# A change to a kernel

A Trainium2 kernel in raw Bass. Each change is traced through the code before it is run; then its result is given, and at the end why.

## The inputs

The reference program's inputs, by name, type and shape:

~~~text
x: float32 [16, 128, 128]
ctx_1024: float32 [16, 128, 128]
L0_xattn_Wq: float32 [16, 128, 64]
L0_xattn_Wk: float32 [16, 128, 64]
L0_xattn_Wv: float32 [16, 128, 64]
L0_xattn_Wo: float32 [1024, 128]
L0_ffn_w_gate: float32 [352, 128]
L0_ffn_w_up: float32 [352, 128]
L0_ffn_w_down: float32 [128, 352]
L1_xattn_Wq: float32 [128, 1024]
L1_xattn_Wk: float32 [128, 1024]
L1_xattn_Wv: float32 [128, 1024]
L1_xattn_Wk_ip: float32 [128, 1024]
L1_xattn_Wv_ip: float32 [128, 1024]
L1_xattn_Wo: float32 [1024, 128]
L1_xattn_bo: float32 [128]
L1_ffn_rw1: float32 [128, 512]
L1_ffn_rb1: float32 [512]
L1_ffn_rw2: float32 [512, 8]
L1_ffn_rb2: float32 [8]
L1_ffn_w1: float32 [8, 128, 512]
L1_ffn_b1: float32 [8, 512]
L1_ffn_w2: float32 [8, 512, 128]
L1_ffn_b2: float32 [8, 128]
~~~

## The kernel

This version passes the check below. Parts that the changes do not touch are left out, as marked.

~~~python
import math
from contextlib import ExitStack
import concourse.bass as bass
from concourse import mybir
ALU = mybir.AluOpType
ACT = mybir.ActivationFunctionType
AX_X = mybir.AxisListType.X
F32 = mybir.dt.float32
F32R = mybir.dt.float32r
I32 = mybir.dt.int32
U32 = mybir.dt.uint32
P = 128
B, S, D = 16, 128, 128
H, HD = 16, 64
INNER = H * HD
PAIR = 2
GROUPS = B // PAIR
HB = 4
BLOCKS = H // HB
STEPS = BLOCKS * 2
TILES = HB * HD // P
TEXT = 77
FF = 352
FT = [(0, 128), (128, 128), (256, FF - 256)]
QB = 16
# ... lines 26 to 38 left out
def build_program(nc, x, ctx_in, L0_Wq, L0_Wk, L0_Wv, L0_Wo, w_gate, w_up, w_down,
# ... lines 40 to 42 left out
    def sem(name):
        return keep.enter_context(nc.semaphore(name))
    def sbuf(name, shape, dt=F32, mem=None):
        return (mem or keep).enter_context(nc.sbuf_tensor(name, shape, dt))
    def psum_banks(names, mem):
        return [mem.enter_context(nc.psum_tensor(n, [P, 512], F32)) for n in names]
    with keep:
# ... lines 50 to 65 left out
        mem = ExitStack()
# ... lines 67 to 69 left out
        causal = sbuf("causal", [P, S], F32, mem)
# ... lines 71 to 76 left out
        mem = ExitStack()
# ... lines 78 to 88 left out
        mem = ExitStack()
# ... lines 90 to 99 left out
        dnT = sbuf("dnT", [P, len(FT), D], F32, mem)
        over = ExitStack()
        fw_raw = sbuf("fw_raw", [P, 2, len(FT), P], F32, over)
        dw_raw = sbuf("dw_raw", [P, FF], F32, over)
        over.close()
        silu_h = sbuf("silu_h", [P, PAIR, FF], F32, mem)
        hqT = sbuf("hqT", [P, PAIR, len(FT), S], F32, mem)
        mem.close()
        w2_sb = sbuf("w2_sb", [P, E, KT_HID, D], F32)
        ffn_rest = sbuf("ffn_rest", [P, FFN_REST])
        gatesT = big_raw[0:E, 0:B * S].rearrange("e (b s) -> e b s", b=B)
        gates_dram = nc.dram_tensor("gates_scratch", (E, B, S), F32, kind="Internal").ap()
        mem = ExitStack()
        rstd = sbuf("rstd", [P, B], F32, mem)
        stats = sbuf("stats", [P, B, 6], F32, mem)
        mean_var = sbuf("mean_var", [P, B, 2], F32, mem)
        w_raw = [sbuf(f"w_raw{i}", [P, INNER], F32, mem) for i in range(3)]
        ctx_sb = sbuf("ctx_sb", [P, B, D], F32, mem)
        xn_sb = [sbuf(f"xn_sb{i}", [P, QUAD, D], F32, mem) for i in range(2)]
        mem.close()
        mem = ExitStack()
        QT = [sbuf(f"QT{i}", [P, TILES, PAIR, S], F32, mem) for i in range(2)]
        KT = [sbuf(f"KT{i}", [P, TILES, PAIR, S], F32, mem) for i in range(2)]
        V = [sbuf(f"V{i}", [P, PAIR, HB * HD], F32, mem) for i in range(2)]
        scores = [sbuf(f"scores{i}", [P, HB, S], F32, mem) for i in range(4)]
        probs = [sbuf(f"probs{i}", [P, HB, S], F32, mem) for i in range(2)]
        probsT = [sbuf(f"probsT{i}", [P, HB, S], F32, mem) for i in range(4)]
        headsT = sbuf("headsT", [P, PAIR, TILES, S], F32, mem)
        st_hi = [sbuf(f"st_hi{i}", [P, PAIR, S], F32R, mem) for i in range(2)]
        st_lo = [sbuf(f"st_lo{i}", [P, PAIR, S], F32R, mem) for i in range(2)]
        neg_max = sbuf("neg_max", [P, 4, 2, HB], F32, mem)
        sums = sbuf("sums", [P, 4, 2, HB], F32, mem)
        rsums = sbuf("rsums", [P, 4, 2, HB], F32, mem)
        mem.close()
        mem = ExitStack()
        hid_hi = [sbuf(f"hid_hi{i}", [P, QUAD, S], F32R, mem) for i in range(KT_HID)]
        hid_lo = [sbuf(f"hid_lo{i}", [P, QUAD, S], F32R, mem) for i in range(KT_HID)]
        gate_bc = sbuf("gate_bc", [P, E, QUAD, S], F32, mem)
        gated = big_raw[:, B * S:B * S + QUAD * S]
        gatesT_q = big_raw[0:E, B * S + QUAD * S:B * S + 2 * QUAD * S]
        accT = sbuf("accT", [P, QUAD, S], F32, mem)
        logits = sbuf("logits", [P, B, E], F32, mem)
        top_val = sbuf("top_val", [P, B, E], F32, mem)
        top_idx = sbuf("top_idx", [P, B, E], U32, mem)
        idx_f = sbuf("idx_f", [P, B, TOPK], F32, mem)
        gate_p = sbuf("gate_p", [P, 4, B], F32, mem)
        pick = sbuf("pick", [P, TOPK, B, E], F32, mem)
        gates = sbuf("gates", [P, B, E], F32, mem)
        mem.close()
        mem = ExitStack()
        pn = psum_banks([f"pn{i}" for i in range(8)], mem)
        mem.close()
        mem = ExitStack()
        ps_scores = psum_banks(["ps_s0", "ps_s1"], mem)
        ps_proj = psum_banks(["ps_j0", "ps_j1"], mem)
        ps_pT, ps_heads = psum_banks(["ps_t", "ps_h"], mem)
        pf = psum_banks(["pf0", "pf1"], mem)
        mem.close()
        mem = ExitStack()
        pm_h = psum_banks(["pm_h0", "pm_h1"], mem)
        pm_y = psum_banks(["pm_y0", "pm_y1"], mem)
        pm_b, pm_l = psum_banks(["pm_b", "pm_l"], mem)
        pm_y += psum_banks(["pm_y2", "pm_y3"], mem)
        mem.close()
        s_x = [sem(f"x_loaded{q}") for q in range(QUADS)]
        s_ctx = [sem(f"ctx_loaded{q}") for q in range(QUADS)]
        s_w0 = [sem(f"w0_loaded{i}") for i in range(3)]
        s_big1 = sem("l1_raw_loaded")
        s_small = sem("small_loaded")
        s_wo0 = sem("l0_wo_loaded")
        s_const = sem("constants")
        s_split0_hi = sem("l0_hi_ready")
        s_split0_lo = sem("l0_lo_ready")
        s_ctxp = sem("ctx_transposed")
        s_ctx_hi = sem("ctx_hi_ready")
        s_ctx_lo = sem("ctx_lo_ready")
        s_split1 = sem("l1_split")
        s_fz = sem("ffn_pad_zeroed")
        s_fw = [sem(f"ffn_w_loaded{i}") for i in range(3)]
        s_bigm = sem("moe_raw_loaded")
        s_w2 = sem("w2_loaded")
        s_splitm = sem("moe_split")
        s_out = sem("out_stored")
        s_bc = [sem(f"gates_of_expert_loaded{e}") for e in range(E)]
        class Chain:
            def __init__(self, eng, name):
                self.eng, self.sem, self.n = eng, sem(name), 0
            def rebase(self, n):
                self.n = n
            def mark(self, ins):
                ins.then_inc(self.sem, 1)
                self.n = self.n + 1
            def need(self):
                self.eng.wait_ge(self.sem, self.n)
            def link(self, ins):
                ins.then_inc(self.sem, 1)
                self.n = self.n + 1
                self.eng.wait_ge(self.sem, self.n)
        def wait_pos(eng, s, n):
            if not isinstance(n, int) or n > 0:
                eng.wait_ge(s, n)
        SS = {k: sem(k) for k in
              ("scores_ready", "masked", "shifted", "exp_ready", "sums_ready", "probs_ready", "pT_ready",
               "pT_copied", "heads_ready", "heads_copied", "out_ready", "x_updated", "q_ready", "k_ready",
               "v_ready", "q_copied", "k_copied", "v_copied", "ctx_staged", "max_ready", "sum_ready",
               "w_quant", "wT_ready", "w_hi", "w_lo", "centerA", "msA", "rstdA", "xq", "tA", "hiA", "loA", "gate",
               "tanh", "gate_read", "up", "h", "hq", "hT", "hT_copied", "down", "x_ffn", "centerC", "msC", "rstdC", "xnC",
               "tC", "hiC", "loC", "centerD", "msD", "rstdD", "xnD", "tD", "hiD", "loD")}
        NG = 2 * GROUPS
        SEGS = [[(0, S)], [(0, TEXT), (TEXT, S)]]
        def l1w(name):
            cols = slice(L1_W[name], L1_W[name] + INNER)
# ... lines 212 to 247 left out
        def trunk_tensor(pe):
            def project_q(m, g, hb, lay):
                wait_pos(pe, SS["k_copied"], m)
                bank = ps_proj[(3 * hb + 1) % 2]
                for t in range(TILES):
                    cols = slice((hb * TILES + t) * P, (hb * TILES + t + 1) * P)
                    ins = three_pass(pe, bank[:, t * 256:(t + 1) * 256], WQ[lay], cols,
                                     xnT_hi[:, bass.ds(g * PAIR, PAIR), :], xnT_lo[:, bass.ds(g * PAIR, PAIR), :])
                ins.then_inc(SS["q_ready"], 1)
            def project_k(m, g, hb, lay):
                wait_pos(pe, SS["v_copied"], m - 1)
                bank = ps_proj[(3 * hb) % 2]
                for t in range(TILES):
                    cols = slice((hb * TILES + t) * P, (hb * TILES + t + 1) * P)
                    for (k0, k1), w in zip(SEGS[lay], WK[lay]):
                        ins = three_pass(pe, bank[:, t * 256 + k0 * PAIR:t * 256 + k1 * PAIR], w, cols,
                                         ctxT_hi[:, bass.ds(g, 1), k0:k1, :], ctxT_lo[:, bass.ds(g, 1), k0:k1, :])
                ins.then_inc(SS["k_ready"], 1)
            def project_v(m, G, hb, lay, last):
                if hb == 0:
                    pe.wait_ge(SS["ctx_staged"], G + 1)
                pe.wait_ge(SS["q_copied"], m + 1 + (not last))
                bank = ps_proj[(3 * hb) % 2]
                cols = slice(hb * HB * HD, (hb + 1) * HB * HD)
                for bb in range(PAIR):
                    dst = bank[:, bb * 256:(bb + 1) * 256]
                    n = 0
                    for i, (w_hi, w_lo) in enumerate(WV[lay]):
                        for st, w in ((st_lo, w_hi), (st_hi, w_lo), (st_hi, w_hi)):
                            ins = nc.tensor.matmul(dst, st[i][:, bb, :], w[:, cols], start=(n == 0),
                                                   stop=(n == 3 * len(SEGS[lay]) - 1))
                            n += 1
                ins.then_inc(SS["v_ready"], 1)
            def slot(s, n, a, c, d):
                if s == 2 and c is not None:
# ... lines 283 to 285 left out
                    for b in range(PAIR):
                        for t, (r0, rn) in enumerate(FT):
# ... lines 288 to 292 left out
                    if isinstance(a, int) and a == 0:
                        pe.wait_ge(SS["w_lo"], 2)
                        pe.wait_ge(SS["w_hi"], 3)
                    wait_pos(pe, SS["h"], a)
                    wait_pos(pe, SS["loD"], a - 3)
                    for b in range(PAIR):
                        ins = nc.tensor.transpose(pf[0][:, b * S:(b + 1) * S], fx[:, b, :], ident[:, :])
                    ins.then_inc(SS["tA"], 1)
                if s == 3 and c is not None:
                    pe.wait_ge(SS["hT_copied"], PAIR * (c + 1))
                    for b in range(PAIR):
                        for t, (r0, rn) in enumerate(FT):
                            ins = nc.tensor.matmul(pf[1][:, b * D:(b + 1) * D], hqT[0:rn, b, t, :], dnT[0:rn, t, :],
                                                   start=(t == 0), stop=(t == len(FT) - 1))
                    ins.then_inc(SS["down"], 1)
                if s in (4, 6) and a is not None:
                    i = s // 2 - 2
                    if i == 0:
                        pe.wait_ge(SS["loA"], a + 1)
                        wait_pos(pe, SS["x_ffn"], a)
                    else:
                        pe.wait_ge(SS["gate_read"], a + 1)
                        wait_pos(pe, SS["loC"], a)
                    for b in range(PAIR):
                        dst = pf[b][:, 0:FF]
                        nc.tensor.matmul(dst, fqT_lo[:, b, :], guT_hi[:, i, :], start=True, stop=False)
                        nc.tensor.matmul(dst, fqT_hi[:, b, :], guT_lo[:, i, :], start=False, stop=False)
                        ins = nc.tensor.matmul(dst, fqT_hi[:, b, :], guT_hi[:, i, :], start=False, stop=True)
                    ins.then_inc(SS["gate"] if i == 0 else SS["up"], 1)
                if s == 5 and c is not None:
                    pe.wait_ge(SS["xnC"], c + 1)
                    if a is not None:
                        pe.wait_ge(SS["gate_read"], a + 1)
                    for b in range(PAIR):
                        ins = nc.tensor.transpose(pf[1][:, b * S:(b + 1) * S], fy[:, b, :], ident[:, :])
                    ins.then_inc(SS["tC"], 1)
                if s == 7 and d is not None:
                    pe.wait_ge(SS["xnD"], d + 1)
                    if a is not None:
                        pe.wait_ge(SS["h"], a + 1)
                    wait_pos(pe, SS["loD"], d)
                    for b in range(PAIR):
                        ins = nc.tensor.transpose(pf[0][:, b * S:(b + 1) * S], fz[:, b, :], ident[:, :])
                    ins.then_inc(SS["tD"], 1)
            def step(G, g, s, lay, prev, first=False, last=False, nxt=None, f=None):
                n = G * STEPS + s
                nxt = lay if nxt is None else nxt
                if s < STEPS:
                    hb, par = s // 2, s % 2
                    m = G * BLOCKS + hb
# ... lines 343 to 360 stand in the diff
                    if par == 1:
                        project_v(m, G, hb, lay, last and hb == BLOCKS - 1)
                    elif hb + 1 < BLOCKS:
                        project_q(m + 1, g, hb + 1, lay)
                        project_k(m + 1, g, hb + 1, lay)
                    elif not last:
                        if nxt != lay:
                            pe.wait_ge(s_split1, 2 * GROUPS)
                        if nxt == 1:
                            pe.wait_ge(SS["loC"], 1 if nxt != lay else g + 2)
                        project_q(m + 1, 0 if nxt != lay else g + 1, 0, nxt)
                        project_k(m + 1, 0 if nxt != lay else g + 1, 0, nxt)
                if first:
                    weights_transpose(pe, s)
                if s % STEPS in (0, 3, 5, 6, 7):
                    slot(s % STEPS, **f)
                if (s >= 2 or not first) and s - 2 < STEPS:
                    pe.wait_ge(SS["probs_ready"], n - 1)
                    wait_pos(pe, SS["pT_copied"], n - 2)
                    for j in range(HB):
                        ins = nc.tensor.transpose(ps_pT[:, j * S:(j + 1) * S], probs[s % 2][:, j, :], ident[:, :])
                    ins.then_inc(SS["pT_ready"], 1)
                if s % STEPS == 2:
                    slot(s % STEPS, **f)
                if s % 2 == 0 and (s >= 4 or not first) and s < STEPS + 4:
                    mr = G * BLOCKS + (s - 4) // 2
                    hr = ((s - 4) // 2) % BLOCKS
                    pe.wait_ge(SS["pT_copied"], n - 2)
                    pe.wait_ge(SS["v_copied"], mr + 1)
                    wait_pos(pe, SS["x_updated"], mr)
                    for bb in range(PAIR):
                        for t in range(TILES):
                            for par in range(2):
                                i = t * 2 + par
                                ins = nc.tensor.matmul(
                                    ps_heads[par * HD:(par + 1) * HD, (bb * TILES + t) * S:(bb * TILES + t + 1) * S],
                                    V[hr % 2][:, bb, i * HD:(i + 1) * HD],
                                    probsT[(s - 4 + par) % 4][:, t * PAIR + bb, :], start=True, stop=True)
                    ins.then_inc(SS["heads_ready"], 1)
                if s % 2 == 1 and (s >= 5 or not first) and s < STEPS + 4:
                    mr = G * BLOCKS + (s - 5) // 2
                    hr = ((s - 5) // 2) % BLOCKS
                    lr = prev if s < 5 else lay
                    pe.wait_ge(SS["heads_copied"], mr + 1)
                    if first and s == 5:
                        pe.wait_ge(s_wo0, 16)
                    if isinstance(G, int) and G == GROUPS and s == 5:
                        pe.wait_ge(s_small, 16 * 8)
                    with_bias = hr == 0 and lr == 1
                    if with_bias:
                        nc.tensor.matmul(ps_heads[:, 0:PAIR * D], ones_row[:, :], bo2[:, :, :],
                                         start=True, stop=False, skip_group_check=True)
                    for bb in range(PAIR):
                        for t in range(TILES):
                            ins = nc.tensor.matmul(ps_heads[:, bb * D:(bb + 1) * D], headsT[:, bb, t, :],
                                                   Wo[lr][:, hr * TILES + t, :],
                                                   start=(t == 0 and not with_bias),
                                                   stop=(t == TILES - 1), skip_group_check=True)
                    ins.then_inc(SS["out_ready"], 1)
                if last and s == 1:
                    bias_transpose(pe)
                if STEPS <= s < STEPS + KT_HID:
                    router_tile(pe, 0, s - STEPS)
            project_q(0, 0, 0, 0)
            project_k(0, 0, 0, 0)
            pe.wait_ge(NS["lo"], QUADS)
            pe.wait_ge(s_ctx_lo, QUADS)
            pe.wait_ge(s_split0_lo, 3)
            trunk(pe, step)
            return slot
        def trunk_scalar(act):
            def copy_q(m, hb):
                act.wait_ge(SS["q_ready"], m + 1)
                nc.scalar.activation(QT[hb % 2][:, :, :, :].rearrange("p t b s -> p (t b s)"),
                                     ps_proj[(3 * hb + 1) % 2][:, :], ACT.Copy,
                                     scale=float(HD) ** -0.5).then_inc(SS["q_copied"], 1)
            def copy_k(m, hb):
                act.wait_ge(SS["k_ready"], m + 1)
                nc.scalar.activation(KT[hb % 2][:, :, :, :],
                                     ps_proj[(3 * hb) % 2][:, :].rearrange("p (t s b) -> p t b s", t=TILES, b=PAIR),
                                     ACT.Copy).then_inc(SS["k_copied"], 1)
            def mean_square(g, which, src, name):
                act.wait_ge(SS["center" + name], g + 1)
                wait_pos(act, SS["rstd" + name], 2 * g - 1)
                for b in range(PAIR):
                    ins = nc.scalar.activation(fsq[:, b, :], src[:, b, :], ACT.Square, scale=float(D) ** -0.5,
                                               accum_out=fms[:, which, b:b + 1])
                ins.then_inc(SS["ms" + name], 1)
            def high(g, bank, name):
                act.wait_ge(SS["t" + name], g + 1)
                nc.scalar.activation(xnT_hi[:, bass.ds(g * PAIR, PAIR), :],
# ... lines 452 to 485 left out
            def step(G, g, s, lay, prev, first=False, last=False, nxt=None, f=None):
                n = G * STEPS + s
                if s < STEPS:
                    hb, par = s // 2, s % 2
                    m = G * BLOCKS + hb
                    if par == 0 and (hb + 1 < BLOCKS or not last):
                        copy_q(m + 1, (hb + 1) % BLOCKS)
                early_slot(s % STEPS, **f)
                if s < STEPS:
                    if par == 0 and (hb + 1 < BLOCKS or not last):
                        copy_k(m + 1, (hb + 1) % BLOCKS)
                    if par == 1:
                        act.wait_ge(SS["v_ready"], m + 1)
                        wait_pos(act, SS["heads_ready"], m - 1)
                        nc.scalar.activation(V[hb % 2][:, :, :].rearrange("p b d -> p (b d)"),
                                             ps_proj[(3 * hb) % 2][:, :], ACT.Copy).then_inc(SS["v_copied"], 1)
                    if lay == 0:
                        act.wait_ge(SS["max_ready"], n + 1)
                        for j in range(HB):
                            ins = nc.scalar.activation(scores[s % 4][:, j, :], scores[s % 4][:, j, :], ACT.Exp,
                                                       bias=neg_max[:, s % 4, 0, j:j + 1])
                    else:
                        act.wait_ge(SS["shifted"], g * STEPS + s + 1)
                        ins = nc.scalar.activation(scores[s % 4][:, :, :], scores[s % 4][:, :, :], ACT.Exp)
                    ins.then_inc(SS["exp_ready"], 1)
                if first:
                    weights_high(act, s)
                slot(s % STEPS, **f)
                if (s >= 2 or not first) and s - 2 < STEPS:
                    act.wait_ge(SS["pT_ready"], n - 1)
                    wait_pos(act, SS["heads_ready"], G * BLOCKS + (s - 6) // 2 + 1)
                    nc.scalar.activation(probsT[(s - 2) % 4][:, :, :].rearrange("p h s -> p (h s)"),
                                         ps_pT[:, :], ACT.Copy).then_inc(SS["pT_copied"], 1)
                if s % 2 == 0 and (s >= 4 or not first) and s < STEPS + 4:
                    mr = G * BLOCKS + (s - 4) // 2
                    act.wait_ge(SS["heads_ready"], mr + 1)
                    wait_pos(act, SS["out_ready"], mr)
                    nc.scalar.activation(headsT[:, :, :, :].rearrange("p b t s -> p (b t s)"),
                                         ps_heads[:, :], ACT.Copy).then_inc(SS["heads_copied"], 1)
                if last and s == 1:
                    bias_copy(act)
                if s == STEPS - 1 and last:
                    nc.scalar.preload_act_table(ACT.Silu)
                if STEPS <= s < STEPS + KT_HID:
                    router_silu(act, 0, s - STEPS)
            nc.scalar.preload_act_table(ACT.Exp)
            copy_q(0, 0)
            copy_k(0, 0)
            trunk(act, step)
            early_slot(6, None, None, None, GROUPS - 1)
            return slot
        def trunk_vector(dve):
            chain, count = Chain(dve, "t_chain"), {}
            def update_x(mr, g):
                dve.wait_ge(SS["out_ready"], mr + 1)
                wait_pos(dve, SS["x_updated"], mr)
                xs = x_sb[:, bass.ds(g * PAIR, PAIR), :]
                nc.vector.tensor_tensor(xs, ps_heads[:, 0:PAIR * D].rearrange("p (b d) -> p b d", b=PAIR), xs,
                                        ALU.add).then_inc(SS["x_updated"], 1)
            def over_keys(v, width):
                return v.rearrange("p (h a) -> p h a", a=1).broadcast_to([P, HB, width])
            def bc_d(v):
                return v.rearrange("p (b a) -> p b a", a=1).broadcast_to([P, PAIR, D])
            def bc_q(v):
                return v.rearrange("p (n a) -> p n a", a=1).broadcast_to([P, v.shape[-1], QB])
            def blocks(t, n):
                return t[:, 0:n].rearrange("p (n q) -> p n q", q=QB)
            def q_max(qs, src, n):
                chain.mark(nc.vector.tensor_reduce(qs[:, 2, 0:n // QB], src, AX_X, ALU.max,
                                                   apply_absolute_value=True))
            def q_inverse(qs, n):
                sc, inv, amax = (qs[:, i, 0:n // QB] for i in range(3))
                chain.need()
                chain.mark(nc.vector.tensor_scalar(sc, amax, 1.0 / 6.0, 1e-12, ALU.mult, ALU.max))
                chain.need()
                chain.mark(nc.vector.tensor_scalar(amax, sc, 1.0 + 2.0 ** -23, None, ALU.mult))
                chain.need()
                chain.mark(nc.vector.reciprocal(inv, amax))
            def q_divide(qs, dst, src):
                chain.need()
                chain.mark(nc.vector.tensor_tensor(dst, src, bc_q(qs[:, 1, 0:src.shape[1]]), ALU.mult))
            def q_exponent(xn, n):
                chain.need()
                chain.mark(nc.vector.tensor_scalar(q_c[:, 0:n].bitcast(I32), xn[:, 0:n].bitcast(I32), EXPONENT,
                                                   None, ALU.bitwise_and))
            def q_magic(n):
                chain.need()
                chain.mark(nc.vector.tensor_scalar(q_c[:, 0:n], q_c[:, 0:n], 1.0, MAGIC, ALU.max, ALU.mult))
            def q_round(xn, n):
                chain.need()
                chain.mark(nc.vector.tensor_tensor(xn[:, 0:n], xn[:, 0:n], q_c[:, 0:n], ALU.add))
            def q_back(xn, n):
                chain.need()
                chain.mark(nc.vector.tensor_tensor(xn[:, 0:n], xn[:, 0:n], q_c[:, 0:n], ALU.subtract))
            def q_scaled(qs, dst, src):
                chain.need()
                return nc.vector.tensor_tensor(dst, src, bc_q(qs[:, 0, 0:src.shape[1]]), ALU.mult)
            def quantise_weights(part):
                i, stage = divmod(part, 7)
                if stage == 0:
                    dve.wait_ge(s_fw[i], 16 * (1 if i == 2 else 2))
                if stage == 2 and i > 0:
                    dve.wait_ge(SS["w_quant"], i)
                n = FF if i == 2 else len(FT) * P
                src = dw_raw[:, :] if i == 2 else fw_raw[:, i, :, :].rearrange("p t n -> p (t n)")
                v, qs = src.rearrange("p (n q) -> p n q", q=QB), q_scale[i % 2]
                if stage == 0:
                    q_max(qs, v, n)
                if stage == 1:
                    q_inverse(qs, n)
                if stage == 2:
                    q_divide(qs, v, v)
                if stage == 3:
                    q_exponent(src, n)
                    q_magic(n)
                if stage == 4:
                    q_round(src, n)
                if stage == 5:
                    q_back(src, n)
                if stage == 6:
                    q_scaled(qs, v, v).then_inc(SS["w_quant"], 1)
            def row_sums(which, xs):
                chain.mark(nc.vector.tensor_reduce(fmean[:, which, :], xs, AX_X, ALU.add))
            def center(which, dst, xs, name):
                chain.need()
                nc.vector.scalar_tensor_tensor(out=dst[:, :, :], in0=bc_d(fmean[:, which, :]), scalar=-1.0 / D,
                                               in1=xs, op0=ALU.mult, op1=ALU.add).then_inc(SS["center" + name], 1)
# ... lines 613 to 627 left out
            def slot(s, part, n, a, c, d):
# ... lines 629 to 665 left out
                        q_scaled(q_scale[1], hv, blocks(q_xn, NH)).then_inc(SS["hq"], 1)
                if a is not None and at == (0, 3):
                    dve.wait_ge(SS["hiA"], a + 1)
                    nc.vector.tensor_tensor(fqT_lo[:, :, :],
                                            pf[0][:, 0:PAIR * S].rearrange("p (b s) -> p b s", b=PAIR),
                                            fqT_hi[:, :, :].bitcast(F32), ALU.subtract).then_inc(SS["loA"], 1)
                if c is not None:
                    if at == (3, 2):
                        dve.wait_ge(SS["down"], c + 1)
                        nc.vector.tensor_tensor(x_of(c), pf[1][:, 0:PAIR * D].rearrange("p (b d) -> p b d", b=PAIR),
                                                x_of(c), ALU.add).then_inc(SS["x_ffn"], 1)
                    if at == (3, 3):
                        dve.wait_ge(SS["x_ffn"], c + 1)
                    if at == (4, 0):
                        row_sums(1, x_of(c))
                        center(1, fy, x_of(c), "C")
                    if at == (4, 3):
                        scale_rows(c, 1, fy, "C").then_inc(SS["xnC"], 1)
                    if at == (5, 3):
                        low(c, pf[1], "C")
                if d is not None:
                    if at == (4, 3):
                        dve.wait_ge(SS["x_updated"], (GROUPS + d + 1) * BLOCKS)
                    if at == (5, 1):
                        row_sums(2, x_of(d))
                    if at == (5, 2):
                        center(2, fz, x_of(d), "D")
                    if at == (6, 2):
                        scale_rows(d, 2, fz, "D").then_inc(SS["xnD"], 1)
                    if at == (7, 3):
                        low(d, pf[0], "D")
                if a is not None:
                    if at == (4, 3):
                        dve.wait_ge(SS["tanh"], a + 1)
                        for b in range(PAIR):
                            ins = nc.vector.scalar_tensor_tensor(out=silu_h[:, b, :], in0=silu_h[:, b, :], scalar=1.0,
                                                                 in1=pf[b][:, 0:FF], op0=ALU.add, op1=ALU.mult)
                        ins.then_inc(SS["gate_read"], 1)
                    if at == (6, 3):
                        dve.wait_ge(SS["up"], a + 1)
                        dve.wait_ge(SS["gate_read"], a + 1)
                        for b in range(PAIR):
                            ins = nc.vector.scalar_tensor_tensor(out=silu_h[:, b, :], in0=silu_h[:, b, :], scalar=0.5,
                                                                 in1=pf[b][:, 0:FF], op0=ALU.mult, op1=ALU.mult)
                        ins.then_inc(SS["h"], 1)
                    if at == (6, 3):
                        dve.wait_ge(SS["h"], a + 1)
                    if at == (7, 0):
                        q_max(q_scale[1], hv, NH)
                    if at == (7, 1):
# ... lines 716 to 721 stand in the diff
                    if first and i > 0 and 2 + 3 * s + i < 21:
                        quantise_weights(2 + 3 * s + i)
                    if first and i == 0:
                        weights_low(dve, s)
                    slot(s % STEPS, i, **f)
                if s == 0:
                    if isinstance(G, int) and G == GROUPS + 1:
                        count["before"] = chain.n
                    if not isinstance(G, int) and lay == 1:
                        count["first"], count["round"] = chain.n, chain.n - count["before"]
                        chain.rebase((g - 2) * count["round"] + count["first"])
                    if isinstance(G, int) and G == NG - 3:
                        chain.rebase(count["first"] + (GROUPS - 5) * count["round"])
                if s % 2 == 0 and (s >= 6 or not first) and s < STEPS + 5:
                    if s >= 6:
# ... lines 737 to 757 stand in the diff
                    dve.wait_ge(SS["exp_ready"], n)
                    for i, (k0, k1) in enumerate(SEGS[before]):
# ... lines 760 to 771 stand in the diff
                                         sums[:, p4, 0:len(SEGS[before]), :]).then_inc(SS["sums_ready"], 1)
                part(2)
                part(3)
            setup_vector(dve, quantise_weights)
            trunk(dve, step)
            for s in (5, 6):
                for i in range(4):
                    slot(s, i, None, None, None, GROUPS - 1)
            return slot
        def trunk_gpsimd(pool):
            def stage(G, g, lay):
                for i, (k0, k1) in enumerate(SEGS[lay]):
                    for st, src in ((st_hi, ctxT_hi), (st_lo, ctxT_lo)):
                        ins = nc.gpsimd.tensor_copy(st[i][:, :, k0:k1],
                                                    src[:, bass.ds(g, 1), k0:k1, :].rearrange("p g s b -> p (g b) s"))
                ins.then_inc(SS["ctx_staged"], 1)
            def rstd_of(g, which, name):
                pool.wait_ge(SS["ms" + name], g + 1)
                nc.gpsimd.tensor_tensor(frstd[:, which, :], fms[:, which, :], eps_sb[:, :],
                                        ALU.add).then_inc(SS["rstd" + name], 1)
                pool.wait_ge(SS["rstd" + name], 2 * g + 1)
                nc.gpsimd.tensor_tensor(frstd[:, which, :], frstd[:, which, :], minus_half[:, 0:PAIR],
                                        ALU.pow).then_inc(SS["rstd" + name], 1)
            def slot(s, n, a, c, d):
                if s == 2 and n is not None:
                    rstd_of(n, 0, "A")
                if s == 4 and c is not None:
                    rstd_of(c, 1, "C")
                if s == 6 and d is not None:
                    rstd_of(d, 2, "D")
            def step(G, g, s, lay, prev, first=False, last=False, nxt=None, f=None):
                n = G * STEPS + s
                nxt = lay if nxt is None else nxt
                slot(s % STEPS, **f)
                if (s >= 1 or not first) and s - 1 < STEPS:
                    r = (s - 1) % 4
                    pool.wait_ge(SS["sums_ready"], n)
                    wait_pos(pool, SS["pT_ready"], n - 2)
                    for i, (k0, k1) in enumerate(SEGS[prev if s == 0 else lay]):
                        ins = nc.gpsimd.tensor_tensor(probs[(s - 1) % 2][:, :, k0:k1], scores[r][:, :, k0:k1],
                                                      rsums[:, r, i, :].rearrange("p (h a) -> p h a", a=1)
                                                      .broadcast_to([P, HB, k1 - k0]), ALU.mult)
                    ins.then_inc(SS["probs_ready"], 1)
                if lay == 0:
                    hi, lo, loaded, n_loads, split, per = l1_hi, l1_lo, s_big1, 5, s_split1, L1_COLS // GROUPS
                else:
                    hi, lo, loaded, n_loads, split, per = moe_hi, moe_lo, s_bigm, 2, s_splitm, MOE_COLS // GROUPS
                s_copy, s_low = ((1, 3), (5, 6))[lay]
                if s == s_copy:
                    if isinstance(g, int) and g == 0:
                        pool.wait_ge(loaded, 16 * n_loads)
                        if lay == 1:
# ... lines 824 to 831 left out
                if s == STEPS - 1 and not last:
                    pool.wait_ge(SS["v_ready"], (G + 1) * BLOCKS)
                    if nxt != lay:
# ... lines 835 to 837 left out
                    stage(G + 1, 0 if nxt != lay else g + 1, nxt)
# ... lines 839 to 845 left out
        RH = slice(0, HID)
        def expert_cols(e, k):
            return slice(HID + e * HID + k * P, HID + e * HID + (k + 1) * P)
# ... lines 849 to 857 left out
        def router_tile(pe, q, k):
            if isinstance(q, int) and q == 0:
                pe.wait_ge(s_splitm, 2 * GROUPS)
                pe.wait_ge(SS["shifted"], GROUPS * STEPS)
            wait_pos(pe, MS["r_silu"], q * KT_HID + k - 1)
            three_pass(pe, pm_h[k % 2][:, :], (moe_hi, moe_lo), slice(k * P, (k + 1) * P),
# ... lines 864 to 989 left out
        def moe_vector(dve, slot):
            for q in range(QUADS):
                dve.wait_ge(MS["lg"], (q + 1) * KT_HID)
                lq = logits[:, bass.ds(q * QUAD, QUAD), :]
                nc.vector.tensor_tensor(lq, pm_l[:, 0:QUAD * E].rearrange("p (b e) -> p b e", b=QUAD),
                                        rb2_bc[:, :].rearrange("p (a e) -> p a e", a=1).broadcast_to([P, QUAD, E]),
                                        ALU.add).then_inc(MS["lg_copied"], 1)
# ... lines 997 to 1013 left out
            def gate_values():
                dve.wait_ge(MS["exp"], 1)
                chain.link(nc.vector.tensor_scalar(gate_p[:, 0, :], gate_p[:, 1, :], 1.0, None, ALU.add))
# ... lines 1017 to 1019 left out
                def over_e(v):
                    return v.rearrange("p (b a) -> p b a", a=1).broadcast_to([P, B, E])
                for c in range(TOPK):
                    chain.link(nc.vector.tensor_tensor(
                        pick[:, c, :, :], over_e(idx_f[:, :, c]),
                        iota_e[:, :].rearrange("p (a e) -> p a e", a=1).broadcast_to([P, B, E]), ALU.is_equal))
                    chain.link(nc.vector.tensor_tensor(pick[:, c, :, :], pick[:, c, :, :], over_e(gate_p[:, 2 + c, :]),
                                                       ALU.mult))
                nc.vector.tensor_tensor(gates[:, :, :], pick[:, 0, :, :], pick[:, 1, :, :],
                                        ALU.add).then_inc(MS["gates"], 1)
# ... lines 1030 to 1051 left out
            def add(q, e):
                dve.wait_ge(MS["y_gated"], q * E + e + 1)
                acc = accT[:, :, :].rearrange("p b s -> p (b s)")
                nc.vector.tensor_tensor(acc, acc, gated[:, :], ALU.add).then_inc(MS["y_summed"], 1)
# ... lines 1056 to 1059 left out
            def finish(q):
                dve.wait_ge(MS["out_ready"], q + 1)
                xq = x_sb[:, bass.ds(q * QUAD, QUAD), :]
                nc.vector.tensor_tensor(xq, pm_l[:, :].rearrange("p (b d) -> p b d", b=QUAD), xq,
                                        ALU.add).then_inc(MS["x_final"], 1)
# ... lines 1065 to 1067 left out
            def terms(q, i, first):
                for e in range(E):
                    at = FIRST[e] if first and e in FIRST else (e + 1) * KT_HID - 1 + GATE_LAG
                    if e > 0 and i == at + 1:
                        add(q, e)
# ... lines 1073 to 1105 left out
        def quad(q):
            return slice(q * QUAD, (q + 1) * QUAD)
# ... lines 1108 to 1119 left out
        def weights_transpose(pe, s):
            if s in (2, 4):
                i = s // 2 - 1
                pe.wait_ge(SS["w_quant"], i + 1)
                for t, (r0, rn) in enumerate(FT):
                    ins = nc.tensor.transpose(pf[i][:, r0:r0 + rn], fw_raw[0:rn, i, t, :], ident[0:rn, 0:rn])
                ins.then_inc(SS["wT_ready"], 1)
            if s == 7:
                pe.wait_ge(SS["w_quant"], 3)
                pe.wait_ge(SS["w_lo"], 1)
                for t, (r0, rn) in enumerate(FT):
                    ins = nc.tensor.transpose(pf[0][0:rn, t * P:(t + 1) * P], dw_raw[:, r0:r0 + rn], ident[:, :])
                ins.then_inc(SS["wT_ready"], 1)
        def weights_high(act, s):
# ... lines 1134 to 1137 left out
            if s == 7:
                act.wait_ge(SS["wT_ready"], 3)
                for t, (r0, rn) in enumerate(FT):
# ... lines 1141 to 1163 left out
        def setup_vector(dve, quantise_weights):
            def statistics(q):
# ... lines 1166 to 1174 left out
                nc.vector.tensor_scalar(rstd[:, quad(q)], mean_var[:, quad(q), 1], EPS, None,
                                        ALU.add).then_inc(NS["stats"], 1)
# ... lines 1177 to 1200 left out
            for q, parts in enumerate(((0,), (1,), (2,), ())):
# ... lines 1202 to 1206 left out
        def load_gates(sp, q, e):
            sp.dma_start(gate_bc[:, e:e + 1, :, :],
                         gates_dram[e:e + 1, bass.ds(q * QUAD, QUAD), :].rearrange("(a e) b s -> a e b s", a=1)
                         .broadcast_to([P, 1, QUAD, S])).then_inc(s_bc[e], 16)
# ... lines 1211 to 1214 left out
        block = keep.enter_context(nc.Block())
        @block.sync
        def _(sp):
# ... lines 1218 to 1220 left out
            for i, w in enumerate((w_gate, w_up)):
# ... lines 1222 to 1230 left out
            for i, w in enumerate((L0_Wq, L0_Wk, L0_Wv)):
# ... lines 1232 to 1239 left out
            for bb in range(PAIR):
                sp.dma_start(bo2[:, bb, :], L1_bo.rearrange("(a n) -> a n", a=1)).then_inc(s_small, 16)
            sp.dma_start(rw2_sb[:, :, :], rw2.rearrange("(k p) e -> p k e", p=P)).then_inc(s_small, 16)
            sp.dma_start(rb2_bc[:, :], rb2.rearrange("(a e) -> a e", a=1).broadcast_to([P, E])).then_inc(s_small, 16)
# ... lines 1244 to 1266 left out
        def _(pool):
            nc.gpsimd.memset(ident[:, :], 0.0).then_inc(s_const, 1)
            nc.gpsimd.memset(fw_raw[:, :, 2, :], 0.0).then_inc(s_fz, 1)
            nc.gpsimd.memset(causal[:, :], 0.0)
# ... lines 1271 to 1280 left out
            nc.gpsimd.affine_select(out=causal[:, :], in_=causal[:, :], compare_op=ALU.is_ge, fill=NEG,
# ... lines 1282 to 1327 left out
~~~

## The check

Each version is built for the chip and then run in the instruction-level simulator with its race detector on. The run must end, and the outputs must be finite and agree with the reference within bounds. A version can fail by a data race, a semaphore race, a deadlock, NaN or inf, wrong values, a read of memory that it has not written, or a refusal by the build. The simulator fills memory that was never written with NaN and refuses most reads of bytes that still belong to an earlier tile.

## Change 1, to the kernel above

~~~diff
--- before.py
+++ after.py
@@ -343,18 +343,22 @@
                     if par == 0:
                         pe.wait_ge(SS["q_copied"], m + 1)
                         pe.wait_ge(SS["k_copied"], m + 1)
-                    l2 = prev if s < 2 else lay
-                    if l2 == 0:
-                        wait_pos(pe, SS["masked"], n - 1)
-                    else:
-                        wait_pos(pe, SS["shifted"], g * STEPS + s - 1)
-                    rows = slice(HD * par, HD * par + HD)
-                    for t in range(TILES):
-                        for bb in range(PAIR):
-                            j = t * PAIR + bb
-                            ins = nc.tensor.matmul(ps_scores[par][:, j * S:(j + 1) * S], QT[hb % 2][rows, t, bb, :],
-                                                   KT[hb % 2][rows, t, bb, :], start=True, stop=True)
-                    ins.then_inc(SS["scores_ready"], 1)
+                    if par == 0:
+                        l2 = prev if s < 2 else lay
+                        if l2 == 0:
+                            wait_pos(pe, SS["masked"], n)
+                        else:
+                            wait_pos(pe, SS["shifted"], g * STEPS + s)
+                        for t in range(TILES):
+                            for bb in range(PAIR):
+                                j = t * PAIR + bb
+                                for half in range(2):
+                                    rows = slice(HD * half, HD * half + HD)
+                                    ins = nc.tensor.matmul(ps_scores[half][:, j * S:(j + 1) * S],
+                                                           QT[hb % 2][rows, t, bb, :], KT[hb % 2][rows, t, bb, :],
+                                                           start=True, stop=True)
+                                    if j == HB - 1:
+                                        ins.then_inc(SS["scores_ready"], 1)
                 if s % STEPS in (1, 4):
                     slot(s % STEPS, **f)
                 if s < STEPS:
@@ -716,6 +720,26 @@
                         q_inverse(q_scale[1], NH)
                     if at == (7, 2):
                         q_divide(q_scale[1], blocks(q_xn, NH), hv)
+            def bank_of(par):
+                return ps_scores[par][:, :].rearrange("p (h s) -> p h s", h=HB)
+            def masked_scores(n, s):
+                dve.wait_ge(SS["scores_ready"], n + 1)
+                wait_pos(dve, SS["probs_ready"], n - 3)
+                nc.vector.tensor_tensor(scores[s % 4][:, :, :], bank_of(s % 2),
+                                        causal[:, :].rearrange("p (a s) -> p a s", a=1).broadcast_to([P, HB, S]),
+                                        ALU.add).then_inc(SS["masked"], 1)
+            def row_max(s, src, lay):
+                for i, (k0, k1) in enumerate(SEGS[lay]):
+                    ins = nc.vector.tensor_reduce(neg_max[:, s % 4, i, :], src[:, :, k0:k1], AX_X, ALU.max,
+                                                  negate=True)
+                ins.then_inc(SS["max_ready"], 1)
+            def shifted_scores(n, s):
+                wait_pos(dve, SS["probs_ready"], n - 3)
+                dve.wait_ge(SS["max_ready"], n + 1)
+                for i, (k0, k1) in enumerate(SEGS[1]):
+                    ins = nc.vector.tensor_tensor(scores[s % 4][:, :, k0:k1], bank_of(s % 2)[:, :, k0:k1],
+                                                  over_keys(neg_max[:, s % 4, i, :], k1 - k0), ALU.add)
+                ins.then_inc(SS["shifted"], 1)
             def step(G, g, s, lay, prev, first=False, last=False, nxt=None, f=None):
                 n = G * STEPS + s
                 def part(i):
@@ -737,21 +761,19 @@
                         update_x(G * BLOCKS + (s - 6) // 2, g)
                     else:
                         update_x(G * BLOCKS + (s - 6) // 2, GROUPS - 1 if prev != lay else g - 1)
-                if s < STEPS:
-                    dve.wait_ge(SS["scores_ready"], n + 1)
-                    wait_pos(dve, SS["probs_ready"], n - 3)
-                    sc = scores[s % 4]
-                    src = ps_scores[s % 2][:, :].rearrange("p (h s) -> p h s", h=HB)
+                if s < STEPS and s % 2 == 0:
                     if lay == 0:
-                        nc.vector.tensor_tensor(sc[:, :, :], src,
-                                                causal[:, :].rearrange("p (a s) -> p a s", a=1).broadcast_to([P, HB, S]),
-                                                ALU.add).then_inc(SS["masked"], 1)
-                        dve.wait_ge(SS["masked"], n + 1)
-                        src = sc[:, :, :]
-                    for i, (k0, k1) in enumerate(SEGS[lay]):
-                        ins = nc.vector.tensor_reduce(neg_max[:, s % 4, i, :], src[:, :, k0:k1], AX_X, ALU.max,
-                                                      negate=True)
-                    ins.then_inc(SS["max_ready"], 1)
+                        for par in range(2):
+                            masked_scores(n + par, s + par)
+                        for par in range(2):
+                            dve.wait_ge(SS["masked"], n + par + 1)
+                            row_max(s + par, scores[(s + par) % 4][:, :, :], lay)
+                    else:
+                        for par in range(2):
+                            dve.wait_ge(SS["scores_ready"], n + par + 1)
+                            row_max(s + par, bank_of(par), lay)
+                        for par in range(2):
+                            shifted_scores(n + par, s + par)
                 part(0)
                 p4, before = (s - 1) % 4, prev if s == 0 else lay
                 if (s >= 1 or not first) and s - 1 < STEPS:
@@ -760,12 +782,6 @@
                         ins = nc.vector.tensor_reduce(sums[:, p4, i, :], scores[p4][:, :, k0:k1], AX_X, ALU.add)
                     ins.then_inc(SS["sum_ready"], 1)
                 part(1)
-                if s < STEPS and lay == 1:
-                    dve.wait_ge(SS["max_ready"], n + 1)
-                    for i, (k0, k1) in enumerate(SEGS[lay]):
-                        ins = nc.vector.tensor_tensor(sc[:, :, k0:k1], src[:, :, k0:k1],
-                                                      over_keys(neg_max[:, s % 4, i, :], k1 - k0), ALU.add)
-                    ins.then_inc(SS["shifted"], 1)
                 if (s >= 1 or not first) and s - 1 < STEPS:
                     dve.wait_ge(SS["sum_ready"], n)
                     nc.vector.reciprocal(rsums[:, p4, 0:len(SEGS[before]), :],
~~~

### Trace

1. Hunks in order.
- Hunk 1 (PE `step`): the score matmuls for both halves move to even `s`. They write `ps_scores[0]` and `ps_scores[1]` alternately, from `QT`/`KT` rows 0:64 and 64:128. The waits become `masked >= n` and `shifted >= g*STEPS+s`. `scores_ready` is incremented twice, at `j == HB-1`.
- Hunk 2 (DVE): new helpers `bank_of`, `masked_scores`, `row_max`, `shifted_scores`, touching `scores[s%4]`, `neg_max`, `ps_scores`, `masked`, `max_ready`, `shifted`, `probs_ready`.
- Hunk 3 (DVE `step`): both steps n and n+1 are handled at even `s`.
- Hunk 4: the old shifted block after `part(1)` is removed, with its wait `max_ready >= n+1`. That wait reappears in `shifted_scores`.

2. Counts of `scores_ready`. TILES=2, PAIR=2, so j runs 0..3 and HB-1=3. At j=3, half 0 increments and then half 1. The value n+1 comes with the last write to bank 0 and n+2 with the last write to bank 1. The Trainium skill, TensorE page, states that matmuls start and end in program order, so each count covers its bank. The total per group stays 8.

3. Row tiles. The two halves are different row tiles (partitions 0 and 64), now adjacent in the queue. They write different banks, `ps_s0` and `ps_s1`, so no bank is shared. Successive writes to one bank come from the same row tile. Operands are F32 slices as before.

4. PE overwriting the banks. At even s, both banks still hold steps n-2 and n-1.
- Layer 0: `masked >= n` covers the readers of steps n-2 and n-1. `row_max` reads SBUF there, so nothing else reads PSUM.
- Layer 1, g=0, s=0 (G=8, n=64): l2=prev=0 and `masked >= 64` is the full count.
- g=0, s=2: `shifted >= 2`. `shifted_scores` waits `max_ready >= n+1` before running, so it follows the `row_max` reads.
- g=1, s=0: `shifted >= 8`, the count after group 0.
This suspicion closes on those waits.

5. Is there a cycle through `probs_ready`? DVE at even step n calls `masked_scores(n+1, s+1)`, which waits `probs_ready >= n-2`.
- Pool at step n' produces probs of step n'-1, which gives count n'. Count n-2 comes from Pool step n-2.
- That step waits `sums_ready >= n-2` (DVE step n-2, earlier) and `pT_ready >= n-4`.
- PE at step n'' waits `probs_ready >= n''-1` and raises `pT_ready` to n''-1. Count n-4 comes from PE step n-3, before PE step n.
No cycle forms. First trips: n=0 gives waits -3 and -2, skipped; n=2 gives -1 and 0, skipped; n=4 gives 1 and 2.

6. Is there a cycle through PE step n's own scores? They need `q_copied`/`k_copied >= m+1` (ACT step n-2) and `masked >= n` (early in DVE step n-2). `update_x` at DVE step n needs `out_ready` from PE step n-1, whose transposes need `probs_ready >= n-2` and `pT_copied >= n-3` (ACT step n-2). All of these come from earlier steps. The new DVE work at step n depends only on the head of PE step n, as the old step-n work did, and on Pool step n-2. At odd steps PE and DVE lose waits and gain none. The ACT waits `max_ready >= n+1` and `shifted >= g*8+s+1` are met no later than before. The FFN slot waits are partly in lines left out, but their order within each engine is unchanged.

7. Reuse of `scores[(s+1)%4]`. Its last user was step n-3: exp on ACT, the sum on DVE, and the probs multiply on Pool. `probs_ready >= n-2` is the completion of probs for step n-3. That instruction waited `sums_ready`, which followed `sum_ready` and `exp_ready`, so all three are ordered before the new write. For slot s%4, `probs_ready >= n-3` covers step n-4. With n=4: slot 0 needs count 1 (step 0) and slot 1 needs count 2 (step 1). Both match.

8. Reuse of `neg_max` in layer 0. `row_max(s+par)` writes slot (s+par)%4, segment 0. The earlier reader is the ACT exp of step n+par-4, as its bias. `row_max` waits `masked >= n+par+1`, and that instruction waited `probs_ready >= n+par-3`, downstream of the exp. Ordered.

9. Reuse of `neg_max` in layer 1. Here `row_max` runs before `shifted_scores`, with only `scores_ready >= n+par+1` in front. The old `probs_ready >= n-3` wait no longer precedes it. Who last read that slot?
- Inside layer 1 the reader is the shifted add of step n+par-4. PE step n waited `shifted >= g*8+s`, so `scores_ready` carries that order.
- At the layer boundary, n=64: slot 0 was read by the ACT exp of step 60 and slot 1 by the exp of step 61, both layer 0 with `bias=neg_max`. DVE step 61 waited `exp_ready >= 61` and DVE step 62 waited `exp_ready >= 62`, which cover exps 60 and 61. Both waits stand earlier in the DVE stream.
- n=66: slots 2 and 3 were read by exps 62 and 63. DVE steps 63 and 64 waited `exp_ready >= 63` and `>= 64`.
- In general DVE has seen `exp_ready >= n-1` before step n, which covers exp n-2, later than n-3.
The earlier write to the same slot is covered by the same chain.

10. Same-engine read-after-write on DVE. `row_max` after `masked_scores` is guarded by `dve.wait_ge(SS["masked"], n + par + 1)`. `shifted_scores(n+par)` waits `max_ready >= n+par+1`, which fires on the last segment reduce, as in the removed block. `max_ready` still rises once per step in both layers, so the global n holds. For n=64 the waits are 65 and 66.

11. Other engines on the score banks. The MoE banks alias in allocation order: `pm_h` lies on `ps_s0` and `ps_s1`. `router_tile` at q=0 waits `shifted >= GROUPS*STEPS` = 64. The last trip g=7, s=6 raises `shifted` to 63 and then 64, so the total is unchanged and both banks are read out. The setup use of `pn` precedes the trunk through `NS["lo"]` and `s_ctx_lo`. While DVE reads bank 0 after count n+1, PE writes only bank 1.

12. `QT`/`KT` reuse. Both halves of block m are now read at the even step, which is earlier than the old odd-step read. `copy_q(m+2)` overwrites that buffer after `q_ready >= m+3`, which comes from a later matmul in the PE order. Semaphore races: each of `masked`, `shifted`, `max_ready` and `scores_ready` has one incrementing engine, in order. In the tail steps s >= STEPS the new block is skipped, as the old one was. The `chain` counts are untouched, because the helpers do not call `mark`. The `trunk` driver is left out; n+par works for either an integer or a loop value of G.

13. Weighing. No step led to a failure. The riskiest new access is the layer-1 `row_max` write to `neg_max[:, (s+1)%4]` without a `probs_ready` wait in front. It is closed by `dve.wait_ge(SS["exp_ready"], n)` of the earlier steps and by the PE wait `shifted >= g * STEPS + s`. The early write to `scores[(s+1)%4]` is closed by `wait_pos(dve, SS["probs_ready"], n - 3)` called with n+1. The forecast is a pass.

Verdict before the run: it passes the check (chance of passing: 85 in 100).

### Result

The version passed the check. It also gave the right result on a Trainium2 chip.

## Why change 1 passed

A near version failed with a data race:

~~~text
PsumBankConflict: PSUM bank conflict (core 0): DVE READ(ps_s) and the earlier PE WRITE(ps_s) both use PSUM bank 0, partitions 0-31, and nothing orders them: the earlier instruction is PE instruction #63 and engine DVE is only synchronized with PE instructions through #48.
Prior Instruction I-2866 :  PE Matmult out=[dt.float32@ps_s_set+384:[[1024, 128], [1, 128]]] in=[dt.float32@KT0_set+384:[[512, 64], [1, 128]], dt.float32@QT0_set+384:[[512, 64], [1, 128]]] start_tensor_calc=True stop_tensor_calc=True tile_size=(64, 128) tile_position=(0, 0) 
[cut]
~~~

From that version to this one (the hunks that bear on the fault; 3 others are left out):

~~~diff
--- before.py
+++ after.py
@@ -151,5 +151,5 @@
         mem.close()
         mem = ExitStack()
-        ps_scores = mem.enter_context(nc.psum_tensor("ps_s", [P, 2, 2, PAIR, S], F32))
+        ps_scores = psum_banks(["ps_s0", "ps_s1"], mem)
         ps_proj = psum_banks(["ps_j0", "ps_j1"], mem)
         ps_pT, ps_heads = psum_banks(["ps_t", "ps_h"], mem)
@@ -344,15 +344,20 @@
                         pe.wait_ge(SS["q_copied"], m + 1)
                         pe.wait_ge(SS["k_copied"], m + 1)
-                    l2 = prev if s < 2 else lay
-                    if l2 == 0:
-                        wait_pos(pe, SS["masked"], n - 1)
-                    else:
-                        wait_pos(pe, SS["shifted"], g * STEPS + s - 1)
-                    for bb in range(PAIR):
-                        for half in range(2):
-                            rows = slice(HD * half, HD * half + HD)
-                            ins = nc.tensor.matmul(ps_scores[:, half, par, bb, :], QT[hb % 2][rows, par, bb, :],
-                                                   KT[hb % 2][rows, par, bb, :], start=True, stop=True)
-                    ins.then_inc(SS["scores_ready"], 1)
+                    if par == 0:
+                        l2 = prev if s < 2 else lay
+                        if l2 == 0:
+                            wait_pos(pe, SS["masked"], n)
+                        else:
+                            wait_pos(pe, SS["shifted"], g * STEPS + s)
+                        for t in range(TILES):
+                            for bb in range(PAIR):
+                                j = t * PAIR + bb
+                                for half in range(2):
+                                    rows = slice(HD * half, HD * half + HD)
+                                    ins = nc.tensor.matmul(ps_scores[half][:, j * S:(j + 1) * S],
+                                                           QT[hb % 2][rows, t, bb, :], KT[hb % 2][rows, t, bb, :],
+                                                           start=True, stop=True)
+                                    if j == HB - 1:
+                                        ins.then_inc(SS["scores_ready"], 1)
                 if s % STEPS in (1, 4):
                     slot(s % STEPS, **f)
@@ -716,4 +721,24 @@
                     if at == (7, 2):
                         q_divide(q_scale[1], blocks(q_xn, NH), hv)
+            def bank_of(par):
+                return ps_scores[par][:, :].rearrange("p (h s) -> p h s", h=HB)
+            def masked_scores(n, s):
+                dve.wait_ge(SS["scores_ready"], n + 1)
+                wait_pos(dve, SS["probs_ready"], n - 3)
+                nc.vector.tensor_tensor(scores[s % 4][:, :, :], bank_of(s % 2),
+                                        causal[:, :].rearrange("p (a s) -> p a s", a=1).broadcast_to([P, HB, S]),
+                                        ALU.add).then_inc(SS["masked"], 1)
+            def row_max(s, src, lay):
+                for i, (k0, k1) in enumerate(SEGS[lay]):
+                    ins = nc.vector.tensor_reduce(neg_max[:, s % 4, i, :], src[:, :, k0:k1], AX_X, ALU.max,
+                                                  negate=True)
+                ins.then_inc(SS["max_ready"], 1)
+            def shifted_scores(n, s):
+                wait_pos(dve, SS["probs_ready"], n - 3)
+                dve.wait_ge(SS["max_ready"], n + 1)
+                for i, (k0, k1) in enumerate(SEGS[1]):
+                    ins = nc.vector.tensor_tensor(scores[s % 4][:, :, k0:k1], bank_of(s % 2)[:, :, k0:k1],
+                                                  over_keys(neg_max[:, s % 4, i, :], k1 - k0), ALU.add)
+                ins.then_inc(SS["shifted"], 1)
             def step(G, g, s, lay, prev, first=False, last=False, nxt=None, f=None):
                 n = G * STEPS + s
@@ -737,20 +762,17 @@
                     else:
                         update_x(G * BLOCKS + (s - 6) // 2, GROUPS - 1 if prev != lay else g - 1)
-                if s < STEPS:
-                    dve.wait_ge(SS["scores_ready"], n + 1)
-                    wait_pos(dve, SS["probs_ready"], n - 3)
-                    sc = scores[s % 4][:, :, :].rearrange("p (a b) s -> p a b s", a=2)
-                    src = ps_scores[:, :, s % 2, :, :]
+                if s < STEPS and s % 2 == 0:
                     if lay == 0:
-                        nc.vector.tensor_tensor(sc, src,
-                                                causal[:, :].rearrange("p (a b s) -> p a b s", a=1, b=1)
-                                                .broadcast_to([P, 2, PAIR, S]), ALU.add).then_inc(SS["masked"], 1)
-                        dve.wait_ge(SS["masked"], n + 1)
-                        src = sc
-                    for i, (k0, k1) in enumerate(SEGS[lay]):
-                        ins = nc.vector.tensor_reduce(
-                            neg_max[:, s % 4, i, :].rearrange("p (a b) -> p a b", a=2), src[:, :, :, k0:k1], AX_X,
-                            ALU.max, negate=True)
-                    ins.then_inc(SS["max_ready"], 1)
+                        for par in range(2):
+                            masked_scores(n + par, s + par)
+                        for par in range(2):
+                            dve.wait_ge(SS["masked"], n + par + 1)
+                            row_max(s + par, scores[(s + par) % 4][:, :, :], lay)
+                    else:
+                        for par in range(2):
+                            dve.wait_ge(SS["scores_ready"], n + par + 1)
+                            row_max(s + par, bank_of(par), lay)
+                        for par in range(2):
+                            shifted_scores(n + par, s + par)
                 part(0)
                 p4, before = (s - 1) % 4, prev if s == 0 else lay
~~~

The weak place is the pair of score banks, which PE now fills together. The PSUM page of the Trainium skill gives the rule: two engines on one bank and quadrant collide even at disjoint columns. The message agrees.

The near version wrote `ps_scores[:, half, par, bb, :]`, so every step touched both banks, and `par` only chose columns. Offset 384 in the message is half 0, par 1, bb 1 (256 + 128): an odd step's write to bank 0. The DVE read is likely the even step's `ps_scores[:, :, s % 2, :, :]`, gated by `scores_ready >= n + 1`, which does not cover the next step's matmuls. PE's wait `masked >= n - 1` lets them overlap. The original kernel had the same wait, but there each parity owned a whole bank.

Here `bank_of(s % 2)` reads one whole bank. `if j == HB - 1` puts each increment on the last write to its bank, so count n+1 leaves no pending write to `ps_s0`. Before refilling, PE waits `masked >= n` or `shifted >= g * STEPS + s`, which covers the readers of steps n-2 and n-1. Adjacent row tiles write different banks through `ps_scores[half]`.

The trace in hindsight. Steps 2 to 4 and 11 decided it: one bank per half, increments on each bank's last write, and the raised PE waits. Step 13 ranked `neg_max` first; the near version's failure points to the score banks.

Step 6 is false in "are met no later than before": in layer 0 at even n, `row_max` now follows `masked_scores(n+1)`, which adds waits `scores_ready >= n+2` and `probs_ready >= n-2` ahead of `max_ready >= n+1`. No cycle results.

Resting on left-out lines or a guess: step 4 (`prev`, from `trunk`), step 6 (FFN slots), step 11 (`pm_h` aliasing, `pn`), step 12 (loop G). The run settles these: no race or deadlock was reported.

To carry over. When matmuls of two pipeline steps are regrouped over PSUM, map every write and read to its 2 KiB bank, not its columns. Check that the reader's count covers the last write to that bank and that the next writer's wait covers every reader of it.
